# A change to a kernel

A Trainium2 kernel in Tile for eight cores. Each change is traced through the code before it is run; then its result is given, and at the end why.

## The inputs

From the reference program:

~~~python
kernel_name = 'mk_seq_preln_d1_jaxref_r4_335a24'
~~~

The reference program's inputs, by name, type and shape, before any split over the cores:

~~~text
L0_attn_x: bfloat16 [8, 1024, 256]
L0_attn_ln_g: bfloat16 [256]
L0_attn_ln_b: bfloat16 [256]
L0_attn_W_in: bfloat16 [1024, 256]
L0_attn_conv_w: bfloat16 [512, 4]
L0_attn_conv_b: bfloat16 [512]
L0_attn_W_xp: bfloat16 [48, 512]
L0_attn_W_dt: bfloat16 [512, 16]
L0_attn_b_dt: bfloat16 [512]
L0_attn_A_log: bfloat16 [512, 16]
L0_attn_D: bfloat16 [512]
L0_attn_W_out: bfloat16 [256, 512]
L0_ffn_router_w: bfloat16 [256, 8]
L0_ffn_router_b: bfloat16 [8]
L0_ffn_we_gate: bfloat16 [8, 256, 256]
L0_ffn_we_up: bfloat16 [8, 256, 256]
L0_ffn_we_down: bfloat16 [8, 256, 256]
~~~

## The kernel

This version passes the check below.

~~~python
from contextlib import ExitStack
from concourse import bass, masks, mybir
BF = mybir.dt.bfloat16
F32 = mybir.dt.float32
FH = mybir.dt.float16
U32 = mybir.dt.uint32
I32 = mybir.dt.int32
ALU = mybir.AluOpType
AF = mybir.ActivationFunctionType
ET = mybir.EngineType
EPS = 1e-5
CHUNKS = [(0, 256), (256, 512), (768, 256)]
NDA = 8
WARM = 7
LIMIT = {"S": 2.0, "G": 3.5, "T": 3.0}
RELEASE = "release"
class Meter:
    def __init__(self):
        self.t = {"V": 0.0, "S": 0.0, "G": 0.0, "T": 0.0}
        self.act = None
    def backlog(self, e):
        return self.t[e] - self.t["V"]
    def settle(self):
        for e in "SGT":
            self.t[e] = max(self.t[e], self.t["V"] - 0.3)
    def cost(self, e, op, args, kw):
        out = args[0] if args else kw["out"]
        shape = list(out.shape)
        n = 1
        for d in shape[1:]:
            n *= d
        if e == "S":
            c = 0.19 + n / 1200.0
            f = kw.get("func", args[2] if len(args) > 2 and op == "activation" else None)
            kind = {AF.Silu: "silu", AF.Softplus: "softplus", AF.Exp: "exp"}.get(f)
            if kind and kind != self.act:
                self.act = kind
                c += 1.28
            return c
        if e == "G":
            return 0.06 + n * 0.00198
        if e == "T":
            return 0.02 + n * 0.00055 * (4 if args[1].dtype == F32 else 1)
        if op == "tensor_tensor_scan":
            return 0.07 + n * 0.00209
        slow = any(getattr(a, "dtype", None) == F32 and len(getattr(a, "shape", ())) > 1 and a.shape[-1] > 1 for a in args)
        return 0.07 + n * (0.00104 if slow else 0.00052)
class Metered:
    def __init__(self, eng, key, meter):
        self.eng, self.key, self.meter = eng, key, meter
    def __getattr__(self, op):
        f = getattr(self.eng, op)
        if op in ("dma_start",) or not callable(f):
            return f
        def call(*args, **kw):
            self.meter.t[self.key] += self.meter.cost(self.key, op, args, kw)
            return f(*args, **kw)
        return call
def input_shard_spec():
    return {"L0_attn_x": (("core_a", "core_b", "hbm"), None, None)}
def kernel(tc, ins, outs):
    nc = tc.nc
    mt = Meter()
    V, S, G, T_ = (Metered(e, k, mt) for e, k in ((nc.vector, "V"), (nc.scalar, "S"), (nc.gpsimd, "G"), (nc.tensor, "T")))
    SY = nc.sync
    x_d = ins["L0_attn_x"]
    out = outs[0]
    NCH = len(CHUNKS)
    with ExitStack() as es:
        cst = es.enter_context(tc.sbuf_pool(name="cst", bufs=1))
        ch = es.enter_context(tc.sbuf_pool(name="ch", bufs=1))
        wk = es.enter_context(tc.sbuf_pool(name="wk", bufs=2))
        drp = es.enter_context(tc.tile_pool(name="drp", bufs=2, space=bass.MemoryType.DRAM))
        pb = es.enter_context(tc.psum_pool(name="pb", bufs=2))
        py = es.enter_context(tc.psum_pool(name="py", bufs=1))
        pf = es.enter_context(tc.psum_pool(name="pf", bufs=2))
        pk = es.enter_context(tc.psum_pool(name="pk", bufs=2))
        pa = es.enter_context(tc.psum_pool(name="pa", bufs=1))
        es.enter_context(tc.manual_schedule(engines={ET.Activation, ET.PE, ET.DVE, ET.Pool}))
        def ct(ci, shape, dt_, name, m=2):
            return ch.tile(shape, dt_, name=name, tag=f"{name}_{ci % m}", bufs=1)
        xt = cst.tile([128, 8, 256], BF, name="xt")
        xv = x_d[0, :, :].rearrange("(b p) d -> p b d", p=128)
        nb0 = CHUNKS[0][1] // 128
        SY.dma_start(out=xt[:, 0:nb0, :], in_=xv[:, 0:nb0, :])
        w_in = ch.tile([128, 8, 256], BF, name="w_in", tag="ev")
        wiv = ins["L0_attn_W_in"][:, :].rearrange("(a p) d -> p a d", p=128)
        cw = cst.tile([128, 4, 4], BF, name="cw")
        S.dma_start(out=cw[:], in_=ins["L0_attn_conv_w"][:, :].rearrange("(a p) k -> p a k", p=128))
        S.dma_start(out=w_in[:, 0:4, :], in_=wiv[:, 0:4, :])
        def colload(name, key, n):
            t = cst.tile([128, n], BF, name=name)
            SY.dma_start(out=t[:], in_=ins[key][:].rearrange("(a p) -> p a", p=128))
            return t
        lng_b = colload("lng_b", "L0_attn_ln_g", 2)
        lnb_b = colload("lnb_b", "L0_attn_ln_b", 2)
        cb_b = colload("cb_b", "L0_attn_conv_b", 4)
        S.dma_start(out=w_in[:, 4:8, :], in_=wiv[:, 4:8, :])
        wxp = cst.tile([48, 512], BF, name="wxp")
        SY.dma_start(out=wxp[:], in_=ins["L0_attn_W_xp"][:, :])
        wdt = cst.tile([128, 4, 16], BF, name="wdt")
        S.dma_start(out=wdt[:], in_=ins["L0_attn_W_dt"][:, :].rearrange("(a p) r -> p a r", p=128))
        alog = cst.tile([128, 4, 16], BF, name="alog")
        S.dma_start(out=alog[:], in_=ins["L0_attn_A_log"][:, :].rearrange("(a p) r -> p a r", p=128))
        bdt_b = colload("bdt_b", "L0_attn_b_dt", 4)
        Dp_b = colload("Dp_b", "L0_attn_D", 4)
        SY.dma_start(out=xt[:, nb0:8, :], in_=xv[:, nb0:8, :])
        w_out = ch.tile([128, 2, 512], BF, name="w_out", tag="x2n")
        SY.dma_start(out=w_out[:], in_=ins["L0_attn_W_out"][:, :].rearrange("(a p) e -> p a e", p=128))
        rw = cst.tile([128, 2, 8], BF, name="rw")
        SY.dma_start(out=rw[:], in_=ins["L0_ffn_router_w"][:, :].rearrange("(a p) e -> p a e", p=128))
        rb = cst.tile([128, 8], BF, name="rb")
        SY.dma_start(out=rb[:], in_=ins["L0_ffn_router_b"][:].unsqueeze(0).broadcast_to([128, 8]))
        wg = cst.tile([128, 8, 2, 256], BF, name="wg")
        wu = cst.tile([128, 8, 2, 256], BF, name="wu")
        wd = cst.tile([128, 8, 2, 256], BF, name="wd")
        idb = cst.tile([128, 128], BF, name="idb")
        masks.make_identity(nc, idb[:])
        mhalf = cst.tile([128, 8], F32, name="mhalf")
        V.memset(mhalf[:], -0.5)
        ebase = cst.tile([128, 64], F32, name="ebase")
        V.memset(ebase[:], 2.718281828459045)
        scr = cst.tile([128, 1], F32, name="scr")
        S.activation(scr[:], mhalf[:, 0:1], AF.Silu)
        stt = cst.tile([128, 8, 6], F32, name="stt")
        mvt = cst.tile([128, 8, 2], F32, name="mvt")
        smt = cst.tile([128, 7, 8], F32, name="smt")
        idh = cst.tile([128, 128], FH, name="idh")
        idf = cst.tile([128, 128], F32, name="idf")
        mk = cst.tile([128, 128, 2], FH, name="mk")
        sel = cst.tile([8, 8, 128], FH, name="sel")
        iota8 = cst.tile([128, 8], F32, name="iota8")
        rbf = cst.tile([128, 8], F32, name="rbf")
        rwf = cst.tile([128, 2, 8], F32, name="rwf")
        woT = cst.tile([128, 4, 256], BF, name="woT")
        wu4 = cst.tile([128, 2, 4, 4, 128], FH, name="wu4")
        wxT = cst.tile([128, 4, 48], BF, name="wxT")
        wdT = cst.tile([16, 512], BF, name="wdT")
        wzT = cst.tile([128, 2, 512], BF, name="wzT")
        dgD = cst.tile([128, 4, 128], BF, name="dgD")
        nA = cst.tile([128, 4, 16], F32, name="nA")
        cols = cst.tile([128, 16], F32, name="cols")
        lng, lnb, cb, bdt, Dp = cols[:, 0:2], cols[:, 2:4], cols[:, 4:8], cols[:, 8:12], cols[:, 12:16]
        cwf = cst.tile([128, 4, 4], F32, name="cwf")
        hst = cst.tile([128, 2, 4, 16], F32, name="hst")
        carry = set()
        wc = cst.tile([128, 2, 4, 16], F32, name="wc")
        wcb = cst.tile([128, 2, 4, 16], BF, name="wcb")
        def rsq(o, i, n):
            t = ch.tile([128, n], F32, name="rsqt", bufs=2)
            V.tensor_scalar(t[:], i, EPS, None, ALU.add)
            G.tensor_tensor(o, t[:], mhalf[:, 0:n], ALU.pow)
        def stats(bs, be):
            n = be - bs
            for b in range(bs, be):
                V.bn_stats(stt[:, b, :], xt[:, b, :])
            for b in range(bs, be):
                V.bn_aggr(mvt[:, b, :], stt[:, b, :])
            m, v = mvt[:, bs:be, 0], mvt[:, bs:be, 1]
            r1, q, g, sc, r1p, nmr, nms = (smt[:, i, bs:be] for i in range(7))
            rsq(r1, v, n)
            yield
            V.tensor_tensor(q, v, r1, ALU.mult)
            V.tensor_tensor(q, q, r1, ALU.mult)
            rsq(g, q, n)
            yield
            V.tensor_tensor(sc, r1, g, ALU.mult)
            V.tensor_scalar(r1p, r1, 1.0, None, ALU.add)
            V.scalar_tensor_tensor(nmr, m, -1.0, r1, ALU.mult, ALU.mult)
            V.scalar_tensor_tensor(nms, m, -1.0, sc, ALU.mult, ALU.mult)
        state = {}
        def vg():
            return G if mt.backlog("G") < 1.0 else V
        def evac():
            return S.copy if mt.backlog("S") < 0.4 else V.tensor_copy
        rr = [0]
        def pft(shape, dt_):
            return pf.tile(shape, dt_, name="pft")
        def pkt(shape, dt_):
            return pk.tile(shape, dt_, name="pkt")
        def any_t(shape, dt_):
            rr[0] += 1
            return (pft if rr[0] % 2 else pkt)(shape, dt_)
        def dgw_make(a, eng):
            t = wk.tile([128, 4, 128], BF, name="dgw", tag="hc", bufs=5)
            for k in range(4):
                if eng is S:
                    S.activation(t[:, k, :], idb[:], AF.Copy, scale=cwf[:, a, k : k + 1])
                else:
                    eng.tensor_scalar(t[:, k, :], idb[:], cwf[:, a, k : k + 1], None, ALU.mult)
            return t
        def wfold(a, dgw):
            for kd in range(2):
                p = any_t([128, 512], F32)
                T_.matmul(p[:], w_in[:, a, kd * 128 : (kd + 1) * 128], dgw[:], start=True, stop=True)
                dst = wu4[:, kd, a, :, :]
                if kd == 0:
                    S.copy(dst, p[:].rearrange("p (k e) -> p k e", k=4))
                else:
                    V.tensor_copy(dst, p[:].rearrange("p (k e) -> p k e", k=4))
        def prep_x():
            V.tensor_copy(cb, cb_b[:])
            p = any_t([128, 4, 48], BF)
            for a in range(4):
                T_.transpose(p[:, a, :], wxp[:, a * 128 : (a + 1) * 128], idb[0:48, 0:48])
            V.tensor_copy(wxT[:], p[:])
            p = any_t([16, 512], BF)
            for a in range(4):
                T_.transpose(p[:, a * 128 : (a + 1) * 128], wdt[:, a, :], idb[:])
            V.tensor_copy(wdT[:], p[:])
            V.tensor_copy(bdt, bdt_b[:])
        def prep_z():
            for kd in range(2):
                p = any_t([128, 512], BF)
                for a in range(4):
                    T_.transpose(p[:, a * 128 : (a + 1) * 128], w_in[:, 4 + a, kd * 128 : (kd + 1) * 128], idb[:])
                V.tensor_copy(wzT[:, kd, :], p[:])
        def prep_g():
            G.tensor_copy(mk[:], idb[:].unsqueeze(2).broadcast_to([128, 128, 2]))
            G.tensor_copy(nA[:], alog[:])
            G.tensor_tensor(nA[:].rearrange("p a n -> p (a n)"), ebase[:], nA[:].rearrange("p a n -> p (a n)"), ALU.pow)
            G.tensor_scalar(nA[:], nA[:], -1.0, None, ALU.mult)
            G.tensor_copy(Dp, Dp_b[:])
            for a in range(4):
                G.tensor_scalar(dgD[:, a, :], idb[:], Dp[:, a : a + 1], None, ALU.mult)
        def prep_late():
            for t, k in ((wg, "L0_ffn_we_gate"), (wu, "L0_ffn_we_up"), (wd, "L0_ffn_we_down")):
                SY.dma_start(out=t[:], in_=ins[k][:, :, :].rearrange("e (a p) f -> p e a f", p=128))
            yield
            for hh in range(2):
                p = pft([128, 4, 128], BF)
                for a in range(4):
                    T_.transpose(p[:, a, :], w_out[:, hh, a * 128 : (a + 1) * 128], idb[:])
                yield
                S.copy(woT[:, :, hh * 128 : (hh + 1) * 128], p[:])
                yield
            masks.make_identity(nc, idf[:])
            i8 = cst.tile([128, 8], I32, name="iota8i")
            G.iota(i8[:], pattern=[[1, 8]], base=0, channel_multiplier=0)
            yield
            V.tensor_copy(iota8[:], i8[:])
            V.tensor_copy(rbf[:], rb[:])
            V.tensor_copy(rwf[:], rw[:])
            V.tensor_copy(sel[:], idb[0:8, 0:8].unsqueeze(2).broadcast_to([8, 8, 128]))
            yield
        def front(ci, pro=False):
            t0, T = CHUNKS[ci]
            nb = T // 128
            b0 = t0 // 128
            ptile = any_t if pro else pft
            xh = ch.tile([128, nb, 256], FH, name="xh")
            res = ct(ci, [128, nb, 256], FH, "res", 3)
            xn = ct(ci, [128, 2, T + 3], FH, "xn")
            state[ci, "xn"], state[ci, "res"] = xn, res
            if ci == 0:
                V.memset(xn[:, :, 0:3], 0.0)
            else:
                po = state[ci - 1, "xn"]
                pT = CHUNKS[ci - 1][1]
                V.tensor_copy(xn[:, :, 0:3], po[:, :, pT : pT + 3])
            def affine(o, i, mul, add, V_args):
                if not pro and mt.backlog("S") < 0.5:
                    S.activation(o, i, AF.Identity, scale=mul, bias=add)
                else:
                    V.tensor_scalar(o, i, *V_args)
            for b in range(nb):
                k = b0 + b
                m_, s_, nm = mvt[:, k, 0:1], smt[:, 3, k : k + 1], smt[:, 6, k : k + 1]
                affine(xh[:, b, :], xt[:, k, :], s_, nm, (m_, s_, ALU.subtract, ALU.mult))
            yield
            ps = []
            for kd in range(2):
                p = ptile([128, T], FH)
                ps.append(p)
                for b in range(nb):
                    T_.transpose(p[:, b * 128 : (b + 1) * 128], xh[:, b, kd * 128 : (kd + 1) * 128], idh[:])
                if not pro:
                    yield
            for kd in range(2):
                S.activation(xn[:, kd, 3:], ps[kd][:], AF.Identity, scale=lng[:, kd : kd + 1], bias=lnb[:, kd : kd + 1])
            yield
            for b in range(nb):
                k = b0 + b
                r_, nm = smt[:, 4, k : k + 1], smt[:, 5, k : k + 1]
                affine(res[:, b, :], xt[:, k, :], r_, nm, (r_, nm, ALU.mult, ALU.add))
            uc = ct(ci, [128, 4, T], FH, "uc")
            sz = ct(ci, [128, 4, T], BF, "sz", 3)
            state[ci, "uc"], state[ci, "sz"] = uc, sz
            pend = {}
            def umm(a):
                p = pend[a] = ptile([128, T], F32)
                for i, (kd, k) in enumerate([(kd, k) for kd in range(2) for k in range(4)]):
                    T_.matmul(p[:], wu4[:, kd, a, k, :], xn[:, kd, k : k + T], start=i == 0, stop=i == 7)
            def zmm(a):
                p = pend[4 + a] = ptile([128, T], F32)
                for kd in range(2):
                    T_.matmul(p[:], wzT[:, kd, a * 128 : (a + 1) * 128], xn[:, kd, 3 : 3 + T], start=kd == 0, stop=kd == 1)
            Bt = ct(ci, [128, nb, 16], FH, "Bt")
            dh = ch.tile([16, T], BF, name="dh")
            dl = ch.tile([16, T], BF, name="dl")
            dt = ct(ci, [128, 4, T], F32, "dt")
            dtu = {}
            Bd = ct(ci, [128, nb, 8, 128, 2], FH, "Bd")
            dT = ct(ci, [128, 4, T], BF, "dT")
            Cb = ct(ci, [128, 16, T], FH, "Cb")
            state[ci, "Bd"], state[ci, "dT"], state[ci, "Cb"] = Bd, dT, Cb
            ev = V.tensor_copy if pro else (lambda o, i: evac()(o, i))
            def usilu(a):
                S.activation(uc[:, a, :], pend[a][:], AF.Silu, bias=cb[:, a : a + 1])
            def zsilu(a):
                S.activation(sz[:, a, :], pend[4 + a][:], AF.Silu)
            def xpB():
                p = pend["B"] = ptile([128, nb, 16], F32)
                for b in range(nb):
                    for a in range(4):
                        T_.matmul(p[:, b, :], uc[:, a, b * 128 : (b + 1) * 128], wxT[:, a, 16:32], start=a == 0, stop=a == 3)
            def xpd():
                p = pend["d"] = ptile([16, T], F32)
                for a in range(4):
                    T_.matmul(p[:], wxT[:, a, 0:16], uc[:, a, :], start=a == 0, stop=a == 3)
            def xpC():
                p = pend["C"] = ptile([16, T], F32)
                for a in range(4):
                    T_.matmul(p[:], wxT[:, a, 32:48], uc[:, a, :], start=a == 0, stop=a == 3)
            def dhl():
                ev(dh[:], pend["d"][:])
                V.tensor_tensor(dl[:], pend["d"][:], dh[:], ALU.subtract)
            def Cout():
                C = ch.tile([16, T], FH, name="C", tag="xh")
                ev(C[:], pend["C"][:])
                Cd = drp.tile([16, T], FH, name="Cd")
                SY.dma_start(out=Cd[:], in_=C[:])
                for g4 in range(4):
                    SY.dma_start(
                        out=Cb[:, 4 * g4 : 4 * g4 + 4, :],
                        in_=Cd[4 * g4 : 4 * g4 + 4, :].unsqueeze(0).broadcast_to([128, 4, T]),
                    )
            def dmm(a):
                p = pend["t", a] = ptile([128, T], F32)
                T_.matmul(p[:], wdT[:, a * 128 : (a + 1) * 128], dh[:], start=True, stop=False)
                T_.matmul(p[:], wdT[:, a * 128 : (a + 1) * 128], dl[:], start=False, stop=True)
            def splus(a):
                S.activation(dt[:, a, :], pend["t", a][:], AF.Softplus, bias=bdt[:, a : a + 1])
            def Bdiag(b, h, eng):
                eng.tensor_tensor(
                    Bd[:, b, 4 * h : 4 * h + 4],
                    mk[:].unsqueeze(1).broadcast_to([128, 4, 128, 2]),
                    Bt[:, b, 8 * h : 8 * h + 8].rearrange("p (g j) -> p g j", j=2).unsqueeze(2).broadcast_to([128, 4, 128, 2]),
                    ALU.mult,
                )
            def dtumul(a, eng):
                dtu[a] = ch.tile([128, T], BF, name="dtu", bufs=2)
                eng.tensor_tensor(dtu[a][:], dt[:, a, :], uc[:, a, :], ALU.mult)
                eng.memset(dt[:, a, 0:1], 1e30)
                state[ci, "dt"] = dt
                state[ci, "dta"] = a
            def wmul():
                G.tensor_tensor(wc[:, ci % 2], nA[:], dt[:, :, 0:1].broadcast_to([128, 4, 16]), ALU.mult)
            def wexp():
                S.activation(wc[:, ci % 2], wc[:, ci % 2], AF.Exp)
                state[ci, "w"] = 3
            def dtT(a):
                p = pend["T", a] = ptile([128, T], BF)
                for b in range(nb):
                    T_.transpose(p[:, b * 128 : (b + 1) * 128], dtu[a][:, b * 128 : (b + 1) * 128], idb[:])
            def dTev(a):
                S.copy(dT[:, a, :], pend["T", a][:])
                state[ci, "ready"] = a
            if pro:
                umm(0)
                umm(1)
                usilu(0)
                umm(2)
                usilu(1)
                umm(3)
                yield
                usilu(2)
                usilu(3)
                xpd()
                dhl()
                xpB()
                S.copy(Bt[:], pend["B"][:])
                zmm(0)
                zmm(1)
                zsilu(0)
                zsilu(1)
                zmm(2)
                zmm(3)
                zsilu(2)
                zsilu(3)
                for b in range(nb):
                    Bdiag(b, 0, V)
                dmm(0)
                dmm(1)
                splus(0)
                dmm(2)
                splus(1)
                dmm(3)
                splus(2)
                dtumul(0, V)
                splus(3)
                dtT(0)
                dtumul(1, V)
                xpC()
                dTev(0)
                yield
                Cout()
                for a in range(1, 4):
                    dtT(a)
                    if a == 1:
                        for b in range(nb):
                            Bdiag(b, 1, V)
                    if a < 3:
                        dtumul(a + 1, V)
                    yield
                    dTev(a)
                return
            umm(0)
            yield
            umm(1)
            yield
            yield "silu"
            for a in range(4):
                usilu(a)
                if a < 2:
                    umm(a + 2)
                else:
                    zmm(a - 2)
                yield
            zsilu(0)
            xpd()
            yield
            zsilu(1)
            zmm(2)
            yield
            dhl()
            zmm(3)
            yield
            zsilu(2)
            zsilu(3)
            yield RELEASE
            xpB()
            yield
            ev(Bt[:], pend["B"][:])
            xpC()
            yield
            Cout()
            yield
            for b in range(nb):
                for h in range(2):
                    Bdiag(b, h, vg())
                    yield
            dmm(0)
            dmm(1)
            yield
            yield "softplus"
            for a in range(4):
                splus(a)
                if a < 2:
                    dmm(a + 2)
                yield
            yield RELEASE
            wmul()
            dtumul(0, vg())
            yield
            dtumul(1, vg())
            yield
            yield "exp"
            wexp()
            yield RELEASE
            for a in range(4):
                dtT(a)
                yield
                dTev(a)
                if a < 2:
                    dtumul(a + 2, vg())
                yield
        def back(ci, o, U, tail=None, alt=False, pt=None):
            t0, T = CHUNKS[ci]
            res, yg = state[ci, "res"], state[ci, "sz"]
            nb = U // 128
            NE = 256 // U
            tg = {"xTf": "x2n"}
            if alt:
                tg = {"x2n": "dT_1", "xTf": "dT_1", "wb": "Bd_1", "sg": "Cb_1", "x2": "uc_1", "xTb": "xn_1"}
            def bt(shape, dt_, name, bufs=1):
                if name in tg:
                    return ch.tile(shape, dt_, name=name, tag=tg[name], bufs=1)
                if alt and name != "ob":
                    return ch.tile(shape, dt_, name=f"{name}_alt")
                return ch.tile(shape, dt_, name=name, bufs=bufs)
            x2 = bt([128, nb, 256], F32, "x2")
            st = bt([128, nb, 6], F32, "st2")
            mv = bt([128, nb, 2], F32, "mv2")
            r2 = bt([128, nb], F32, "r2")
            x2n = bt([128, nb, 256], F32, "x2n")
            ptile = pt or pkt
            p = ptile([128, nb, 256], F32)
            for b in range(nb):
                for a in range(4):
                    T_.matmul(p[:, b, :], yg[:, a, o + b * 128 : o + (b + 1) * 128], woT[:, a, :], start=a == 0, stop=False)
                T_.matmul(p[:, b, :], idh[:], res[:, o // 128 + b, :], start=False, stop=True)
            yield
            if tail is None:
                yield
                yield
                evac()(x2[:], p[:])
            else:
                V.tensor_copy(x2[:], p[:])
            for b in range(nb):
                V.bn_stats(st[:, b, :], x2[:, b, :])
            for b in range(nb):
                V.bn_aggr(mv[:, b, :], st[:, b, :])
            rsq(r2[:], mv[:, :, 1], nb)
            yield
            yield
            yield
            nm2 = bt([128, nb], F32, "nm2")
            on_act = tail is None and mt.backlog("S") < 0.5
            if on_act:
                V.scalar_tensor_tensor(nm2[:], mv[:, :, 0], -1.0, r2[:], ALU.mult, ALU.mult)
            for b in range(nb):
                if on_act:
                    S.activation(x2n[:, b, :], x2[:, b, :], AF.Identity, scale=r2[:, b : b + 1], bias=nm2[:, b : b + 1])
                else:
                    V.tensor_scalar(x2n[:, b, :], x2[:, b, :], mv[:, b, 0:1], r2[:, b : b + 1], ALU.subtract, ALU.mult)
            yield
            xTf = bt([128, 2, U], F32, "xTf")
            xTb = bt([128, 2, U], BF, "xTb")
            p = ptile([128, 2, U], F32)
            for kd in range(2):
                for b in range(nb):
                    T_.transpose(p[:, kd, b * 128 : (b + 1) * 128], x2n[:, b, kd * 128 : (kd + 1) * 128], idf[:])
            yield
            (evac() if tail is None else V.tensor_copy)(xTb[:], p[:])
            S.copy(xTf[:], p[:])
            yield
            sg = bt([128, 8, 2, U], BF, "sg")
            def gu(w, e0):
                p = ptile([128, NE, 2, U], F32)
                for e in range(NE):
                    for f in range(2):
                        for kd in range(2):
                            T_.matmul(p[:, e, f, :], w[:, e0 + e, kd, f * 128 : (f + 1) * 128], xTb[:, kd, :], start=kd == 0, stop=kd == 1)
                return p
            L = bt([128, nb, 8], F32, "L")
            m8 = bt([128, nb, 8], F32, "m8")
            i8 = bt([128, nb, 8], U32, "i8")
            i8f = bt([128, nb, 2], F32, "i8f")
            w12 = bt([128, nb, 3], F32, "w12")
            w8 = bt([128, 2, nb, 8], F32, "w8")
            wT = bt([8, U], FH, "wT")
            wb = bt([128, 8, U], FH, "wb")
            def router():
                p = ptile([128, nb, 8], F32)
                for b in range(nb):
                    for kd in range(2):
                        T_.matmul(p[:, b, :], xTf[:, kd, b * 128 : (b + 1) * 128], rwf[:, kd, :], start=kd == 0, stop=kd == 1)
                yield
                V.tensor_tensor(L[:], p[:], rbf[:].unsqueeze(1).broadcast_to([128, nb, 8]), ALU.add)
                for b in range(nb):
                    V.max(m8[:, b, :], L[:, b, :])
                V.tensor_tensor(w12[:, :, 2:3], m8[:, :, 1:2], m8[:, :, 0:1], ALU.subtract)
                G.tensor_tensor(w12[:, :, 2], ebase[:, 0:nb], w12[:, :, 2], ALU.pow)
                for b in range(nb):
                    V.max_index(i8[:, b, :], m8[:, b, :], L[:, b, :])
                V.tensor_copy(i8f[:], i8[:, :, 0:2])
                yield
                yield
                yield
                V.tensor_scalar(w12[:, :, 0:1], w12[:, :, 2:3], 1.0, None, ALU.add)
                V.reciprocal(w12[:, :, 0:1], w12[:, :, 0:1])
                V.tensor_tensor(w12[:, :, 1:2], w12[:, :, 2:3], w12[:, :, 0:1], ALU.mult)
                for b in range(nb):
                    for i in range(2):
                        WE.tensor_scalar(w8[:, i, b, :], iota8[:], i8f[:, b, i : i + 1], w12[:, b, i : i + 1], ALU.is_equal, ALU.mult)
                WE.tensor_tensor(w8[:, 0], w8[:, 0], w8[:, 1], ALU.add)
                yield
                p = ptile([8, U], F32)
                for b in range(nb):
                    T_.transpose(p[:, b * 128 : (b + 1) * 128], w8[:, 0, b, :], idf[:])
                yield
                (evac() if tail is None else V.tensor_copy)(wT[:], p[:])
                if tail is None:
                    wd_ = drp.tile([8, U], FH, name="wd_")
                    SY.dma_start(out=wd_[:], in_=wT[:])
                    SY.dma_start(out=wb[:], in_=wd_[:].unsqueeze(0).broadcast_to([128, 8, U]))
                    return
                yield
                for e0 in range(0, 8, 512 // U):
                    p = ptile([128, 512 // U, U], F32)
                    for j in range(512 // U):
                        T_.matmul(p[:, j, :], sel[:, e0 + j, :], wT[:], start=True, stop=True)
                    yield
                    V.tensor_copy(wb[:, e0 : e0 + 512 // U, :], p[:])
            nE = 8 // NE
            WE = G if tail is None else V
            rt = router()
            pg = [gu(wg, 0)]
            next(rt)
            yield
            next(rt)
            pg.append(gu(wg, NE))
            yield
            yield "silu"
            for i in range(nE):
                S.activation(sg[:, i * NE : (i + 1) * NE], pg[i][:], AF.Silu)
                if i + 2 < nE:
                    pg.append(gu(wg, (i + 2) * NE))
                if next(rt, "end") == "end":
                    rt = iter(())
                yield
            yield RELEASE
            for _ in rt:
                yield
            while state.get("acc") and tail is None:
                yield
            state["acc"] = True
            acc = pa.tile([128, nb, 256], F32, name="acc") if tail != 1 else pb.tile([128, nb, 256], F32, name="bp")
            def sgw(i):
                e0 = i * NE
                (vg() if tail is None else V).tensor_tensor(
                    sg[:, e0 : e0 + NE], sg[:, e0 : e0 + NE], wb[:, e0 : e0 + NE, :].unsqueeze(2).broadcast_to([128, NE, 2, U]), ALU.mult
                )
            def down(e0, aw):
                for e in range(NE):
                    for b in range(nb):
                        for f in range(2):
                            T_.matmul(
                                acc[:, b, :],
                                aw[:, e, f, b * 128 : (b + 1) * 128],
                                wd[:, e0 + e, f, :],
                                start=e0 + e == 0 and b == 0 and f == 0,
                                stop=e0 + e == 7 and f == 1,
                                skip_group_check=True,
                            )
            if tail is None:
                for _ in range(4):
                    yield
                sgw(0)
                yield
                sgw(1)
                yield
                sgw(2)
            else:
                sgw(0)
                sgw(1)
                sgw(2)
            pu = [gu(wu, 0)]
            yield
            paw = None
            for i in range(nE):
                e0 = i * NE
                if i + 1 < nE:
                    pu.append(gu(wu, e0 + NE))
                aw = wk.tile([128, NE, 2, U], BF, name="aw", bufs=2)
                if tail is None and mt.backlog("S") < 0.5:
                    us = wk.tile([128, NE, 2, U], BF, name="us", bufs=1)
                    S.copy(us[:], pu[i][:])
                    V.tensor_tensor(aw[:], us[:], sg[:, e0 : e0 + NE], ALU.mult)
                else:
                    V.tensor_tensor(aw[:], pu[i][:], sg[:, e0 : e0 + NE], ALU.mult)
                if i + 3 < nE:
                    sgw(i + 3)
                if paw:
                    down(*paw)
                paw = (e0, aw)
                yield
            down(*paw)
            yield
            yield
            ob = bt([128, nb * 256], BF, "ob", 2)
            V.tensor_tensor(ob[:], acc[:].rearrange("p b d -> p (b d)"), x2[:].rearrange("p b d -> p (b d)"), ALU.add)
            state["acc"] = False
            if tail is None:
                send([(t0 + o, U, ob)])
            else:
                state["ob", tail] = (t0 + o, U, ob)
            yield
        def send(parts):
            evs = []
            for i, (t, U, ob) in enumerate(parts):
                evs.append(ch.tile([128, 8, U * 2], BF, name="ev", tag="Bd_0" if i else "ev"))
            with tc.collective(replica_groups=[list(range(8))], shared_outs=[e[:] for e in evs], sems=len(parts)) as cc:
                for e, sem, (t, U, ob) in zip(evs, cc.sems, parts):
                    cc.remote_dma_broadcast_einops(e[:], ob[:], remote_sem=sem, repeat="R p f -> S p R f")
                for e, sem in zip(evs, cc.sems):
                    cc.wait_inc(sem, 16, acquire=[e[:]])
            for e, (t, U, ob) in zip(evs, parts):
                for b in range(U // 128):
                    SY.dma_start(
                        out=out[:, t + b * 128 : t + (b + 1) * 128, :].rearrange("r p d -> p r d"),
                        in_=e[:, :, b * 256 : (b + 1) * 256],
                    )
        seq = [(ci, a, n) for ci in range(NCH) for a in range(4) for n in range(16)]
        NS = len(seq)
        dA_t, bp_t, hh_t, hc_t, y_t = {}, {}, {}, {}, {}
        done = {}
        emitted, bpe, ymp, yep = [0], [0], [0], [0]
        def exp_to(s):
            while emitted[0] <= min(s, NS - 1):
                e = emitted[0]
                ci, a, n = seq[e]
                if state.get((ci, "dta"), -1) < a:
                    return
                T = CHUNKS[ci][1]
                k = 512 // T
                if n % k == 0:
                    dA_t["cur"] = wk.tile([128, k, T], F32, name="dA", bufs=NDA)
                t = dA_t["cur"]
                S.activation(t[:, n % k, :], state[ci, "dt"][:, a, :], AF.Exp, scale=nA[:, a, n : n + 1])
                dA_t[e] = t
                done[e] = mt.t["S"]
                emitted[0] += 1
        def bp_to(s):
            while bpe[0] <= min(s, NS - 1):
                ci, a, n = seq[bpe[0]]
                if state.get((ci, "ready"), -1) < a:
                    return
                T = CHUNKS[ci][1]
                w = None
                if ci:
                    c2 = ci % 2
                    w = wcb[:, c2, a, :]
                    if (ci, a) not in carry:
                        G.tensor_tensor(w, wc[:, c2, a, :], hst[:, 1 - c2, a, :], ALU.mult)
                        carry.add((ci, a))
                k = 512 // T
                p = pb.tile([128, k, T], F32, name="bp")
                for b in range(T // 128):
                    T_.matmul(
                        p[:, :, b * 128 : (b + 1) * 128],
                        state[ci, "dT"][:, a, b * 128 : (b + 1) * 128],
                        state[ci, "Bd"][:, b, n // 2, :, n % 2 : n % 2 + k].rearrange("p t j -> p j t"),
                        start=True,
                        stop=w is None or b > 0,
                        skip_group_check=True,
                    )
                    if b == 0 and w is not None:
                        T_.matmul(p[:, :, 0], idb[:], w[:, n : n + k], start=False, stop=True, skip_group_check=True)
                bp_t[bpe[0]] = p
                done["b", bpe[0]] = mt.t["T"]
                bpe[0] += k
        def ymm(s):
            n = seq[s][2]
            if n == 3:
                while yep[0] < s - 3:
                    yev(yep[0])
                    yep[0] += 1
                for i in range(3):
                    ymm1(s - 3 + i)
            if n >= 3:
                ymm1(s)
        def ymm1(s):
            ci, a, n = seq[s]
            T = CHUNKS[ci][1]
            k, g = 512 // T, 1024 // T
            if n == 0:
                if a % k == 0:
                    y_t["cur"] = py.tile([128, k, T], F32, name="y")
                y_t[ci, a] = y_t["cur"][:, a % k, :]
                T_.matmul(y_t[ci, a], dgD[:, a, :], state[ci, "uc"][:, a, :], start=True, stop=False)
            T_.matmul(y_t[ci, a], idb[:], hc_t[ci, a, n // g][:, n % g, :], start=False, stop=n == 15)
        def yev(s):
            ci, a, n = seq[s]
            if n == 15:
                sz = state[ci, "sz"]
                V.tensor_tensor(sz[:, a, :], y_t[ci, a], sz[:, a, :], ALU.mult)
        def lag(ci):
            return 8 if CHUNKS[ci][1] == 256 else 6
        def scan_step(s):
            ci, a, n = seq[min(s, NS - 1)]
            T = CHUNKS[ci][1]
            k, g = 512 // T, 1024 // T
            if s < NS:
                exp_to(s + k - 1)
                bp_to(s - s % k + k)
            YD = lag(ci)
            while yep[0] <= min(s - YD - 3, NS - 1):
                yev(yep[0])
                yep[0] += 1
            while ymp[0] <= min(s - YD, NS - 1):
                ymm(ymp[0])
                ymp[0] += 1
            if s >= NS:
                return
            if n % g == 0:
                hh_t[0] = wk.tile([128, g, T], BF, name="hh", bufs=3)
            hh = hh_t[0]
            if n % k == 0:
                mt.t["V"] = max(mt.t["V"], done[s + k - 1] + 0.1, done["b", s] + 0.1)
                V.tensor_tensor_scan(
                    hh[:, n % g : n % g + k, :].rearrange("p k t -> p (k t)"),
                    dA_t[s][:].rearrange("p k t -> p (k t)"),
                    bp_t.pop(s)[:].rearrange("p k t -> p (k t)"),
                    0.0,
                    ALU.mult,
                    ALU.add,
                )
            dA_t.pop(s)
            if n % g == g - 1:
                q = n // g
                if ci + 1 < NCH:
                    G.tensor_copy(hst[:, ci % 2, a, g * q : g * q + g], hh[:, :, T - 1])
                hc = wk.tile([128, g, T], BF, name="hc", bufs=5)
                (V if s == NS - 1 or mt.backlog("G") > 2.2 else G).tensor_tensor(hc[:], hh[:], state[ci, "Cb"][:, g * q : g * q + g, :], ALU.mult)
                hc_t[ci, a, q] = hc
        class Stream:
            def __init__(self):
                self.q = []
                self.credit = 0.0
                self.kind = None
                self.want = None
                self.ok = lambda: True
            def busy(self):
                return bool(self.q)
            def step(self, other):
                if not self.q:
                    return False
                if self.want:
                    if other.kind not in (None, self.want) or not (other.kind or self.want == "exp" or self.ok()):
                        return False
                    self.kind, self.want = self.want, None
                    return self.step(other)
                while True:
                    r = next(self.q[0], "end")
                    if r == RELEASE:
                        self.kind = None
                    else:
                        break
                if r == "end":
                    self.q.pop(0)
                elif r is not None:
                    self.want = r
                    return self.step(other)
                return True
        F, B = Stream(), Stream()
        def units(ci):
            T = CHUNKS[ci][1]
            return [(ci, o, 256) for o in range(0, T, 256)]
        def prologue():
            nb0 = CHUNKS[0][1] // 128
            warm = pa.tile([128, 4, 128], F32, name="acc")
            for _ in range(9):
                T_.matmul(warm[:], idb[:], idb[:].unsqueeze(1).broadcast_to([128, 4, 128]), start=True, stop=True)
            st = stats(0, nb0)
            next(st)
            V.tensor_copy(idh[:], idb[:])
            V.tensor_copy(cwf[:], cw[:])
            next(st)
            d0 = dgw_make(0, V)
            d3 = dgw_make(3, S)
            d1 = dgw_make(1, V)
            wfold(0, d0)
            next(st, None)
            G.tensor_copy(lng, lng_b[:])
            G.tensor_copy(lnb, lnb_b[:])
            f = front(0, pro=True)
            next(f)
            d2 = dgw_make(2, V)
            wfold(1, d1)
            wfold(3, d3)
            next(f)
            wfold(2, d2)
            prep_g()
            prep_x()
            next(f)
            prep_z()
            next(f)
            F.q.append(f)
            F.q.append(stats(nb0, 8))
            F.q.append(prep_late())
        prologue()
        def room():
            return all(mt.backlog(e) < LIMIT[e] for e in LIMIT)
        s, ED = 0, 11
        late = None
        now = [0]
        def ok():
            k = 512 // CHUNKS[seq[now[0]][0]][1]
            return now[0] < 0 or emitted[0] >= min(NS, now[0] + k * 5) or seq[emitted[0]][0] != seq[now[0]][0]
        F.ok = B.ok = ok
        for e in "SGT":
            mt.t[e] = mt.t["V"]
        while s < NS + ED + 1:
            ci = seq[min(s, NS - 1)][0]
            if s < NS and s == ci * 64 and ci + 1 < NCH:
                F.q.append(front(ci + 1))
            if s < NS and ci >= 1 and s == ci * 64 + ED + 1:
                us = units(ci - 1)
                if ci == NCH - 1 and len(us) > 1:
                    F.q.append(back(*us[0], pt=pft))
                    late = back(*us[1], alt=True)
                else:
                    B.q.extend(back(*u) for u in us)
            if s < NS and late and s == ci * 64 + ED + 7:
                B.q.append(late)
                late = None
            if s < NS:
                nci, na, _ = seq[min(s + 4, NS - 1)]
                now[0] = -1 if state.get((nci, "ready"), -1) < na else s
                while state.get((nci, "ready"), -1) < na:
                    if not F.step(B):
                        B.step(F)
                if not (F.kind or B.kind):
                    k = 512 // CHUNKS[ci][1]
                    top = s + k * (NDA - 1) - 1
                    exp_to(min(s + 2 * k - 1, top))
                    while s % k == 0 and emitted[0] <= min(top, NS - 1) and mt.backlog("S") < 1.1:
                        e0 = emitted[0]
                        exp_to(e0)
                        if emitted[0] == e0:
                            break
            now[0] = s if s < NS else -1
            if s + 6 < NS:
                cj, aj, nj = seq[s + 6]
                if cj and nj == 0 and state.get((cj, "w"), -1) >= aj:
                    c2 = cj % 2
                    G.tensor_tensor(wcb[:, c2, aj, :], wc[:, c2, aj, :], hst[:, 1 - c2, aj, :], ALU.mult)
                    carry.add((cj, aj))
            scan_step(s)
            mt.settle()
            if F.busy() and (s < 6 or F.kind or room()):
                F.step(B)
            if B.busy() and (B.kind or room()):
                B.step(F)
            if s < NS and CHUNKS[ci][1] == 512:
                for x, y in ((F, B), (B, F)):
                    if x.kind:
                        x.step(y)
            s += 1
        now[0] = -1
        S.activation(scr[:], mhalf[:, 0:1], AF.Silu)
        while F.busy() or B.busy():
            F.step(B)
            B.step(F)
        F.q.append(back(NCH - 1, 0, 128, 0, pt=pft))
        B.q.append(back(NCH - 1, 128, 128, 1, alt=True))
        hot = pb.tile([128, 512], F32, name="bp")
        def warm(k):
            for _ in range(k):
                T_.matmul(hot[:], idb[:], wzT[:, 0, :], start=True, stop=True)
        it = 0
        while F.busy() or B.busy():
            for x, y in ((F, B), (B, F)):
                if x.busy():
                    x.step(y)
                if it < WARM:
                    warm(1)
            it += 1
        send([state["ob", 0], state["ob", 1]])
~~~

## The check

Each version is built for the chip and then run in the instruction-level simulator with its race detector on. The run must end, and the outputs must be finite and agree with the reference within bounds. A version can fail by a data race, a semaphore race, a deadlock, NaN or inf, wrong values, a read of memory that it has not written, or a refusal by the build. The simulator fills memory that was never written with NaN and refuses most reads of bytes that still belong to an earlier tile. Tile gives a tile its slot at its first write; tiles of one tag take their slots in the order in which the code first writes them, while other ready work may be reordered; a deadlock over slots is found when the kernel is built.

## Change 1, to the kernel above

~~~diff
--- before.py
+++ after.py
@@ -607,9 +607,13 @@
                 S.activation(sg[:, i * NE : (i + 1) * NE], pg[i][:], AF.Silu)
                 if i + 2 < nE:
                     pg.append(gu(wg, (i + 2) * NE))
-                if next(rt, "end") == "end":
+                if (tail is not None or i < 3) and next(rt, "end") == "end":
                     rt = iter(())
                 yield
+                if tail is None and i == nE // 2 - 1:
+                    yield RELEASE
+                    yield
+                    yield "silu"
             yield RELEASE
             for _ in rt:
                 yield
~~~

### Trace

1. The diff has two hunks inside `back`. (a) `next(rt, "end")` in the silu loop gains the guard `tail is not None or i < 3`. This moves the router's later pieces: the `[8, U]` PSUM tile, `wT`, the DRAM tile `wd_` and `wb`. (b) After trip `i == nE // 2 - 1` with `tail is None` come `yield RELEASE`, `yield`, `yield "silu"`. These touch only `Stream.kind` and `Stream.want`. No tile, tag, shape or semaphore is new.

2. Sizes. With `tail is None`, `units` gives U=256, so nb=2, NE=1, nE=8 and the break is at i=3. The two tail calls have U=128, NE=2, nE=4. Their guard is always true and the break never fires, so they are unchanged.

3. Router trips by hand. Before the loop, the first `next(rt)` emits the logits matmuls and the second emits the max, `w12` and `i8f`. Then i=0 and i=1 take the two empty yields, and i=2 emits the `w8` work. Formerly i=3 emitted the transposes and i=4 emitted `wT` and the DMAs. Now `rt` pauses after `w8`. Is the remainder lost? No: `for _ in rt: yield` resumes it, giving transposes, one yield, then `wT`, `wd_` and `wb`, and the return. `sgw(0)` comes later still, so `wb` is written before it is read in program order, and Tile orders the DMA with the reader.

4. PSUM slots in the two-slot `ptile` pool. Trip i=2 emits silu of pg2 then gu for pg4. Trip i=3 emits silu of pg3 then gu for pg5. At the break pg4 and pg5 fill both slots. Does anything else then ask for that pool before silu of pg4? A B-stream back uses `pkt`, while `front` and `prep_late` in F use `pft`. When a back runs in F with `pt=pft`, the other one is `late`, which uses `pkt`, and F's queue is served one generator at a time. Nothing intrudes. The PE instruction for pg5 waits only on silu of pg3, already earlier on ScalarE. After the loop the transposes take a slot whose silu reader has already been emitted. That is less tight than before.

5. Stream protocol. On RELEASE, `step` sets `kind = None` and loops to the bare yield, returning True. The next step yields "silu", sets `want`, and recurses into the test. Can both streams stay blocked? A refusal through `other.kind` means the other stream holds a kind and so has no want; it can step until it releases. A refusal through `ok()` vanishes where `now[0]` is -1, which the forced `while state.get(...)` loop and the drain both set. In the main loop `s` advances anyway. No endless Python loop follows.

6. Exps in the gap. With no kind held, `exp_to` may run ahead, bounded by `top = s + k * (NDA - 1) - 1`. That keeps to eight `dA` slots, whose earlier scans are already emitted, so ScalarE never waits on a later scan. Softplus or exp from `front` may also fall there; its PSUM is in `pf`, and its producers are emitted before it.

7. `acc` and the wk tags. `aw` and `us` are used only after `state["acc"] = True`, which, with `tail is None`, excludes a second back. The break lies before that claim, so a stream waiting for silu holds no `acc`.

8. Does the delay make two backs overlap on one-slot tags? `back(0,0,256)` enters B at s=76, and F gets `back(1,0,256)` at s=140, sharing `x2`, `sg`, `wb`. If the first had not reached its `ob` add, V would meet the new `x2` write ahead of the old one's last reader, a deadlock. Counting yields: about 11 before silu, 8 in the loop, about 18 after. The change adds one for the gap and one for the router, so roughly 39 steps against 64 scan steps, with extra steps while a kind is held at T=512. The added waits behind `front(2)`'s softplus or exp are a few steps each, and the forced loop near s=124 drives F to release. There is slack, though `room()` depends on the meter and cannot be totalled exactly.

9. The second pair: `late` uses `alt` tags or `_alt` names, sharing only `ob` (two slots). Its `Bd_1` and `Cb_1` slots belong to chunk 1, whose last readers are emitted around s=128 to 138, before s=146. A later `wb` only helps.

10. Weighing: values are unchanged, every moved instruction keeps its producer ahead of it, and no pool gains a cyclic wait. The riskiest access is the delayed router transpose and `wb` write, closed by `for _ in rt: yield`. The residual risk is the overlap in step 8. The forecast is a pass.

Verdict before the run: it passes the check (chance of passing: 83 in 100).

### Result

The version passed the check.

## Why change 1 passed

A near version deadlocked:

~~~text
concourse.bass_interp.DeadlockException: Deadlock detected!
Tile pkt_1638 (needed by I-1639, InstMatmult from kernel.py::57) is waiting for a slot of tag 'pkt' (without tag= or offset=, a tile's tag is its name) of pool 'pk' (bufs=2); all of that tag's slots are held by pkt_1619, pkt_1633.
If the tiles on a line above must be live at the same time, raise bufs= for their tag or give some of them another tag.
Core 0, ins I-1640, InstMatmult from kernel.py::57 deadlocked waiting for instruction I-1639, InstMatmult from kernel.py::57 to start in instruction I-1640
[cut]
~~~

From that version to this one:

~~~diff
--- before.py
+++ after.py
@@ -608,5 +608,5 @@
                 if i + 2 < nE:
                     pg.append(gu(wg, (i + 2) * NE))
-                if next(rt, "end") == "end":
+                if (tail is not None or i < 3) and next(rt, "end") == "end":
                     rt = iter(())
                 yield
~~~

The tightest place is the router's `p = ptile([8, U], F32)`, drawn from the same two-slot `pkt` tag as the gate tiles. At `i == 3` with `tail is None`, gate tiles 4 and 5 hold both slots, and tile 4 is freed only by its `AF.Silu`, which the new break puts after `yield RELEASE`, a bare `yield` and `yield "silu"`.

The near version still called `next(rt, "end")` on that trip, so the router transposes entered the PE queue ahead of the break. Its message fits: a Matmult needing `pkt_1638` waits while `pkt_1619` and `pkt_1633` hold the tag (likely gate tiles 4 and 5), and `I-1640`, likely the second transpose, waits for `I-1639`. During the gap this stream holds no kind, so other ScalarE work that depends on PE work behind the stuck transpose can be emitted before the silu. Which instruction closed the cycle is not named.

Here `(tail is not None or i < 3)` stops the router after `w8`. `for _ in rt:` resumes it once all eight silus are emitted, so the slot it takes already has its reader ahead in the queue. In the kernel before the change, the kind stayed held between the transposes and the next silu. The rule comes from the message and the code.

On a chip. No chip run of this version is shown, and a pass in the simulator leaves that open.

The trace in hindsight. The forecast was right. Steps 3 and 4 decided it: the router pauses after `w8`, and the later transposes find their slot's silu already emitted.

Step 1, "two hunks": the diff has one hunk with two edits. Step 9, "sharing only `ob` (two slots)": the two backs also share `acc`, `aw`, `us`, `rsqt`, `wd_` and `ev`; `state["acc"]` serializes the first three. Step 9, "around s=128 to 138": the last readers of `Bd_1` and `Cb_1` are emitted by s=127. Step 8, "V would meet the new `x2` write": `evac()` may put that write on ScalarE, and V would then stall at `bn_stats`.

Step 8's 11, 8 and 18 yields, 39 with the two added, recount correctly; its overlap doubt rested on an untotalled meter, and the pass settles it for this build.

To carry over. When a break that releases an engine's turn is put into a loop over two-slot PSUM tiles, check that no PE instruction issued before the break needs a slot whose freeing read is issued after it.
